# A change to a kernel

A Trainium2 kernel in raw Bass. Each change is traced through the code before it is run; then its result is given, and at the end why.

## The inputs

The reference program's inputs, by name, type and shape:

~~~text
x: float32 [4, 256, 128]
ctx_1024: float32 [4, 1601, 128]
mask_Bx1xSxS2_if1: int32 [4, 1, 256, 1601]
L0_xattn_Wqkv: float32 [384, 128]
L0_xattn_Wout: float32 [128, 128]
L0_xattn_b_out: float32 [128]
L0_xattn_Wgate: float32 [128, 128]
L0_xattn_b_gate: float32 [128]
L0_xattn_gamma: float32 [128]
L0_xattn_beta: float32 [128]
L0_ffn_weight: float32 [128, 128]
L0_ffn_aux_weight1: float32 [128, 128]
L0_ffn_aux_weight2: float32 [128, 128]
L0_ffn_bias: float32 [128]
L1_xattn_wq: float32 [128, 128]
L1_xattn_bq: float32 [128]
L1_xattn_wk: float32 [128, 128]
L1_xattn_bk: float32 [128]
L1_xattn_wv: float32 [128, 128]
L1_xattn_bv: float32 [128]
L1_xattn_wo: float32 [128, 128]
L1_xattn_bo: float32 [128]
L1_ffn_gate_W: float32 [128, 8]
L1_ffn_gate_b: float32 [8]
L1_ffn_expert_W: float32 [8, 128, 128]
L1_ffn_expert_b: float32 [8, 128]
~~~

## The kernel

This version passes the check below. Parts that the changes do not touch are left out, as marked.

~~~python
from contextlib import ExitStack, contextmanager
import concourse.bass as bass
from concourse import mybir
import numpy as np
NB, SQ, SK, D = 4, 256, 1601, 128
H, HD = 16, 8
E = 8
NT = NB * SQ
TS = 124
KT = (SK + TS - 1) // TS
LAST = SK - TS * (KT - 1)
ROWS = SK // KT
SKP = TS * KT
HG = 4
NG = H // HG
BASIS, WIN = 128, 12
TERMS = [(0, 0), (0, 1), (1, 0), (1, 1), (0, 2), (2, 0)]
# ... lines 18 to 26 left out
VC = HD + 1
# ... lines 28 to 42 left out
def stage(nc, G, carried=()):
    used = list(carried)
    def sem(name):
        used.append(nc.alloc_semaphore(name=f"{name}_again"))
        return used[-1]
    G["sem"] = sem
# ... lines 49 to 51 left out
CHUNKS = [(0, 1), (1, 5), (5, 9), (9, KT)]
NC = len(CHUNKS)
CHUNK_KEYS = [(TS * t0, min(TS * t1, SK)) for t0, t1 in CHUNKS]
LOW, HIGH = 6, 7
EPS = 1e-5
KEY_STEPS = [1 + (t1 - t0 + 1) // 2 for t0, t1 in CHUNKS]
LATE = ("wout", "wout_t", "wgate", "ffn_wt", "ffn_a1t", "ffn_a2", "L1_wq", "L1_wo")
COLUMNS = ("b_out", "b_gate", "b_ffn", "bq", "bk", "bv", "bo")
class SideBanks:
# ... lines 61 to 63 left out
    def fill(self, bank, *what):
        self.fillings[bank] += 1
        self.number[(bank, *what)] = self.fillings[bank]
        return self.fillings[bank]
# ... lines 68 to 74 stand in the diff
    if j == 0:
        first = {2: (0, 2), 8: (0, 3), 24: (1, 0), 28: (1, 1), 40: (1, 2), 46: (1, 3)}
    elif j < NB - 1:
        first = {at: (j + 1, n) for n, at in enumerate((10, 14, 20, 26) if j == 1 else (8, 12, 18, 26))}
    else:
        return None
    for at, (b, n) in first.items():
        if slot - at in KEY_OFFSETS[:key_steps(b, n)]:
# ... lines 83 to 95 stand in the diff
    return (34, 38, 42) if j == NB - 1 else (30, 34, 38) if j == NB else (26, 30, 34)
SPREAD_X_AT = ((0, 14), (0, 17))
QUERIES_AT = ((0, 15), (0, 18))
TURN_RSTD_AT = {(0, 22): 1, (1, 6): 2, (2, 6): 3}
CENTRE_X_AT = ((0, 20), (0, 34))
# ... lines 101 to 114 stand in the diff
    return range(first, first + ahead), range(first + ahead, first + ahead + after)
# ... lines 116 to 122 stand in the diff
def expert_at(j, slot):
    steps = (8, 10, 22, 24, 34, 38, 42, 46)
    return steps.index(slot) if j > NB and slot in steps else None
def main_path(nc, G):
    ps, checks = G["ps"], G["checks"]
    kst, qst, ident, ones_mean = G["k_side"], G["q_side"], G["ident"], G["ones_mean"]
    UB, NJ = KT * NG, 2 * NB
    with ExitStack() as ctx:
# ... lines 131 to 133 left out
        def sem(name):
            sems.append(nc.alloc_semaphore(name=name))
            return sems[-1]
# ... lines 137 to 140 left out
        def prob_slot(u):
            return u % 4 if u < WIDE_FROM * UB else (u - WIDE_FROM * UB) % 7
# ... lines 143 to 191 left out
        KW = max(k1 - k0 for k0, k1 in CHUNK_KEYS)
        k0_all, k1 = sb("k0", [128, 3, KW]), sb("k1", [128, 2, KW])
        ka, kb = k0_all[:, 0:2, :], k0_all[:, 2, :]
        kp0, kp1 = sb("k0_parts", [128, 2, 3, KW], BF16), sb("k1_parts", [128, 2, 3, KW], BF16)
        v1s = sb("v1", [128, 2, 4, H, VC])
        with ExitStack() as tables:
            k_table = tables.enter_context(nc.sbuf_tensor("k_table_sb", [128, 2 * SK], F32))
# ... lines 199 to 208 left out
        side = SideBanks()
        made, seen = ({bank: sem(f"side{bank}_{what}") for bank in (LOW, HIGH)} for what in ("filled", "read"))
        (x_in, xrest_in, xtok_in, xtok_rest_in, w0_in, beta_in, ident_in, wk1_in, q_tab_in, pick_in, q2_in, late_in, expert_in, r_out, r_in, rt_in, tok_all_in,
         v0_out, q0_out, q_in, k1_in, v1_in, shift_in, shift2_in, mask_in, out_sem) = (sem(n) for n in (
            "x_in", "x_rest_in", "x_tok_in", "x_tok_rest_in", "w0_in", "beta_in", "ident_in", "wk1_in", "q_tab_in", "pick_in", "q2_in", "late_in",
            "expert_in", "r_out", "r_in", "rt_in", "tok_all_in", "v0_out", "q0_out", "q_in", "k1_in", "v1_in", "shift_in", "shift2_in", "mask_in", "out_sem"))
        tok_in, ct_in = ([sem(f"{a}_in{n}") for n in range(NC)] for a in ("tok", "ct"))
        table_in = [sem(f"table_in{n}") for n in range(NC)]
        bias_in = [sem(f"bias_in{n}") for n in range(3)]
        k_in = [sem(f"k_in{n}") for n in range(NC)]
# ... lines 219 to 225 stand in the diff
            "xq_ready", "q_cosd", "q_sind", "q_full", "q_hi", "q_rest", "q_mid", "q_lo", "residual_added", "w_scaled"))
        (bn_done, aggr_done, var_done, rs_ready, cn_ready, r_spread, k0_full, hi0, rest0, mid0, lo0, rest1, mid1, lo1) = (sem(n) for n in (
            "bn_done", "aggr_done", "var_done", "rs_ready", "cn_ready", "r_spread", "k0_full", "hi0", "rest0", "mid0", "lo0",
            "rest1", "mid1", "lo1"))
        (scores_ready, probs_ready, probs_used, sums_copied, mask_seen, zeroed, den_ready, den_below, den_inside, batch_done,
         all_inside, checked) = (sem(n) for n in (
            "scores_ready", "probs_ready", "probs_used", "sums_copied", "mask_seen", "zeroed", "den_ready", "den_below", "den_inside",
            "batch_done", "all_inside", "checked"))
        (resid, post_aggr, post_var, post_normed, ffn_done, post_pow, o_diff, gated, q1_full, q1_hi, q1_rest, q1_mid, q1_lo, bz_summed,
         folds, gate_exp, gate_step, expert_sum) = (sem(n) for n in (
            "residual", "post_aggr", "post_var", "post_normed", "ffn_done", "post_pow", "o_diff", "gated", "q1_full", "q1_hi", "q1_rest",
            "q1_mid", "q1_lo", "bz_summed", "folds", "gate_exp", "gate_step", "expert_sum"))
        first_made, first_seen = sem("first_sample"), sem("first_maxima")
        (e_stats, e_aggr, e_var, gw_centred, last_made, last_scaled, last_sum, last_added, last_step, rank_step, prs_halved, comb_ready,
         comb_r_ready) = (sem(n) for n in (
            "e_stats", "e_aggr", "e_var", "gate_w_centred", "last_made", "last_scaled", "last_sum", "last_added", "last_step", "rank_step",
            "prs_halved", "comb_ready", "comb_r_ready"))
        y_done = [sem(f"y_done{t}") for t in range(TT)]
        least_ready, lowest_ready = sem("least_ready"), sem("lowest_ready")
        QL = 16 * len(TERMS)
# ... lines 246 to 268 left out
        def late_chunk(b, n):
            return NC * (b - LATE_FROM) + n
# ... lines 271 to 281 left out
        def tensor_program(pe):
# ... lines 283 to 304 left out
            def spread_rstd(bank, n):
                for t in range(*CHUNKS[n]):
                    r = rows_of(t)
                    at = TS * (t - CHUNKS[n][0])
# ... lines 309 to 342 left out
            def keys(b, n, k):
                (t0, t1), (k_0, k_1) = CHUNKS[n], CHUNK_KEYS[n]
                w = k_1 - k_0
                if k == 0:
                    pe.wait_ge(cn_ready, NC * b + n + 1)
# ... lines 348 to 371 left out
            def second_layer_keys(b, n, what):
                k_0, k_1 = CHUNK_KEYS[n]
                pe.wait_ge(ct_late_in, 16 * (b - LATE_FROM + 1))
                if "k1" in what:
                    fill(HIGH, "k1", b, n)
                    pe.matmul(ps[:, HIGH, 0:k_1 - k_0], wk1[:], ct[:, k_0:k_1], start=True, stop=True).then_inc(made[HIGH], 1)
                if "v1" in what:
                    fill(LOW, "v1", b, n)
                    one_layer_values(LOW, n, 1).then_inc(made[LOW], 1)
            def sample(j, c):
                if c == 0:
                    pe.wait_ge(q_in, QL * (j + 1))
                    if j < NB:
                        pe.wait_ge(k_in[0], QL * (j + 1))
                    else:
                        pe.wait_ge(k1_in, QL * (j - NB + 1))
# ... lines 388 to 412 left out
            def scores(u):
                j, t, g = u // UB, u % UB // NG, u % NG
                bias, n = j < NB, [t0 for t0, _ in CHUNKS].index(t) if t in [t0 for t0, _ in CHUNKS] else None
                width = rows_of(t)
                at = slice(TS * t, TS * t + width)
                if u >= 2:
                    pe.wait_ge(probs_ready, u - 1)
                if u % UB == 0:
# ... lines 421 to 428 stand in the diff
                    if t:
                        pe.wait_ge(far_k_in[(0, 1, 5).index(t)], 32)
                if bias and g == 0 and t % 2 == 0 and t:
                    pe.wait_ge(far_q_in[query_slot(j, run)], far_queries(j, run))
                    if run == 1:
                        pe.wait_ge(q2_in, QL * (j + 1))
                        pe.wait_ge(shift2_in, 32 * (j + 1))
                banks = (2 * (u % 2), 2 * (u % 2) + 1)
                for i in range(2):
                    for half, bank in enumerate(banks):
                        rows = slice(HALF * half, HALF * half + HALF)
                        last = pe.matmul(ps[0:width, bank, SQ * i:SQ * (i + 1)], kst[rows, j % 2, 2 * g + i, at],
                                         qst[rows, query_slot(j, run), 2 * g + i, :], start=i == 0, stop=True, skip_group_check=True)
                if bias:
                    for half, bank in enumerate(banks):
                        rows = slice(HALF * half, HALF * half + HALF)
                        last = pe.matmul(ps[0:width, bank, :].rearrange("p (i n) -> p i n", n=SQ)[:, :, first_near(run):first_near(run) + NEAR],
                                         G["bias_w"][rows, at], near[rows, t:t + 1, :].broadcast_to((HALF, 2, NEAR)),
                                         start=False, stop=True, skip_group_check=True)
                last.then_inc(scores_ready, 1)
            def values(u):
                j, t, g = u // UB, u % UB // NG, u % NG
# ... lines 451 to 458 left out
                if j >= NB and t == 0 and g == 0:
                    pe.wait_ge(v1_in, 16 * (j - NB + 1))
# ... lines 461 to 466 left out
                last.then_inc(probs_used, 1)
# ... lines 468 to 647 left out
            for u in range(0, NJ * UB, 2):
                j, pair = u // UB, u % UB // 2
# ... lines 650 to 678 left out
        def sync_program(sp):
# ... lines 680 to 685 left out
            def store_rstd(b):
                sp.wait_ge(rs_ready, b + NC)
                sp.dma_start(G["r_dram"][b].rearrange("(p t) -> p t", t=KT), rs_row[:]).then_inc(r_out, 16)
            def load_rstd(b):
                sp.wait_ge(r_out, 16 * b)
                sp.wait_ge(made[LOW], side.of(LOW, "k0", b - 1, NC - 1))
                sp.dma_start(cn[:], G["r_dram"][b:b + 1, 0:SK].broadcast_to((128, SK))).then_inc(r_in, 16)
# ... lines 693 to 697 left out
            def place_keys(b, n, which=(0, 1, 2)):
                c, s = NC * b + n, n % 2
                k_0, k_1 = CHUNK_KEYS[n]
                if n == 0 and b > 1:
                    sp.wait_ge(scores_ready, UB * (b - 1))
# ... lines 703 to 707 left out
            def load_queries_of(j):
# ... lines 709 to 712 left out
                if j > 1:
                    sp.wait_ge(scores_ready, UB * (j - 1))
                    sp.wait_ge(q_in, QL * j)
                place_queries(j, 0, q_in)
            def load_second_copy(j):
                sp.wait_ge(q2_in, QL * j)
                place_queries(j, 1, q2_in)
                place_far(j, 1)
                place_shift(j, 1, shift2_in)
            def place_queries(j, run, done):
                for r, (part, _) in enumerate(TERMS):
                    sp.dma_start(qst[r::HD, query_slot(j, run), :, :], qp[:, part, columns(j % NB)]).then_inc(done, 16)
            def place_far(j, run):
                slot, which = query_slot(j, run), run if j < NB else len(RUNS)
                if run > 1:
                    sp.wait_ge(scores_ready, UB * j + NG * RUNS[run - 2][1])
                for rows, part in ((slice(FAR[0], 128, HD), G["far_q"][which, 0]),
                                   (slice(FAR[1], MAIN_SHIFT_ROW, HD), G["far_q"][which, 1, 0:HD - 1]),
                                   (slice(HALF + FAR[1], HALF + MAIN_SHIFT_ROW, HD), G["far_q"][which, 1, HD:2 * HD - 1])):
                    sp.dma_start(qst[rows, slot, :, :], part.unsqueeze(1).broadcast_to((part.shape[0], H8, SQ))).then_inc(far_q_in[slot], 16)
            def load_second_keys(j, terms):
                b = j - NB
                if b == 0:
                    for s in range(2):
                        sp.wait_ge(k1_out[s], 16 * LATE_FROM * NC // 2)
# ... lines 738 to 752 stand in the diff
                if m >= 2:
                    sp.wait_ge(k1_late_out[s], 16 * (m // 2))
                    sp.wait_ge(v1_late_out[s], 16 * (m // 2))
                sp.wait_ge(seen[LOW], side.of(LOW, "v1", b, n))
                sp.dma_start(G["v_dram"][1, b, :, t0:t1], v1s[:, s, 0:t1 - t0]).then_inc(v1_late_out[s], 16)
                sp.wait_ge(lo1, NC * b + n + 1)
                sp.dma_start(G["k_dram"][1, b, :, :, k_0:k_1], kp1[:, s, :, 0:k_1 - k_0]).then_inc(k1_late_out[s], 16)
            def load_second_values(j):
                b = j - NB
                if b == 0:
# ... lines 763 to 771 stand in the diff
                sp.dma_start(v[:, j % 2], G["v_dram"][1, b]).then_inc(v1_in, 16)
            def load_shift(j):
                sp.wait_ge(seen[LOW], side.of(LOW, "maxima", j))
# ... lines 775 to 779 left out
            def store_output(b):
                if b:
                    sp.wait_ge(out_sem, 16 * TT * b)
                for t in range(TT):
                    sp.wait_ge(seen[LOW], side.of(LOW, "expert", b, t))
                    at = b * SQ + 128 * t
                    sp.dma_start(G["out"][at:at + 128], y[:, b % 2, t, :]).then_inc(out_sem, 16)
            def load_tables(n):
                k_0, k_1 = CHUNK_KEYS[n]
# ... lines 789 to 830 left out
            place_far(0, 6)
# ... lines 832 to 839 left out
            for j in range(1, NB - 1):
                place_far(j, 2)
                load_queries_of(j + 1)
                place_far(j + 1, 0)
                place_keys(j + 1, 0)
                place_far(j, 3)
                place_keys(j + 1, 1)
                place_far(j, 4)
                if j + 2 < NB:
                    store_rstd(j + 2)
                place_keys(j + 1, 2)
# ... lines 851 to 860 stand in the diff
                if j == NB - 1:
                    place_far(j, 2)
                    load_second_keys(j + 1, range(0, 3))
                    load_queries_of(j + 1)
                    place_far(j + 1, 0)
                    place_far(j, 3)
                    load_second_keys(j + 1, range(3, 5))
                    place_far(j, 4)
                    load_second_keys(j + 1, range(5, 6))
                    place_far(j, 5)
                    load_second_values(j + 1)
                    place_far(j, 6)
                else:
# ... lines 874 to 896 stand in the diff
            for s in range(2):
                sp.wait_ge(k0_out[s], 16 * NB * NC // 2)
            redo_of["SP"] = read_redo(sp)
        def stored(sp):
            sp.wait_ge(out_sem, 16 * TT * (NB - 1))
        def store_last(sp):
            stored(sp)
            for t in range(TT):
                at = (NB - 1) * SQ + 128 * t
                sp.wait_ge(y_done[t], 1)
                sp.dma_start(G["out"][at:at + 128], y[:, (NB - 1) % 2, t, :]).then_inc(out_sem, 16)
            sp.wait_ge(out_sem, 16 * TT * NB)
        def gpsimd_program(pool):
            def look_at_mask(i):
                if i:
                    pool.wait_ge(mask_seen, i)
                b, (c, k_0, k_1) = i // 4, MASK_PIECES[i % 4]
                pool.dma_start(mask_q[:, 0:k_1 - k_0], G["mask"][b, 128 * c:128 * c + 128, k_0:k_1]).then_inc(mask_in, 16)
            def norm_context(b, n):
                k_0, k_1 = CHUNK_KEYS[n]
# ... lines 917 to 919 left out
            def power_of(t0, t1):
                pool.wait_ge(var_done, 1 + CHUNKS.index((t0, t1)))
                pool.tensor_tensor(rs[0:TS, 0, t0:t1], rs[0:TS, 0, t0:t1], power[0:TS, t0:t1], ALU.pow).then_inc(rs_ready, 1)
            def power_of_rows(b):
                pool.wait_ge(var_done, b + NC)
# ... lines 925 to 929 left out
            def parts(b, n):
                c, s = NC * b + n, n % 2
                w = CHUNK_KEYS[n][1] - CHUNK_KEYS[n][0]
                if b < LATE_FROM:
                    pool.wait_ge(seen[HIGH], side.of(HIGH, "k1", b, n))
                    pool.tensor_tensor(k1[:, s, 0:w], k1[:, s, 0:w], kp1[:, s, 0, 0:w], ALU.subtract).then_inc(rest1, 1)
# ... lines 936 to 939 left out
                if b < LATE_FROM:
                    pool.wait_ge(mid1, c + 1)
                    pool.tensor_tensor(kp1[:, s, 2, 0:w], k1[:, s, 0:w], kp1[:, s, 1, 0:w], ALU.subtract).then_inc(lo1, 1)
                pool.wait_ge(mid0, c + 1)
                pool.tensor_tensor(kp0[:, s, 2, 0:w], ka[:, s, 0:w], kp0[:, s, 1, 0:w], ALU.subtract).then_inc(lo0, 1)
            def store_keys(b, n, which="kv"):
# ... lines 946 to 950 left out
                if "v" in which:
                    bank = last_values(b, n)
                    pool.wait_ge(seen[bank], side.of(bank, "v", b, n))
                    if b < LATE_FROM:
                        pool.dma_start(G["v_dram"][1, b, :, t0:t1], v1s[:, s, 0:t1 - t0]).then_inc(v1_out[s], 16)
# ... lines 956 to 958 left out
                if n == NC - 1:
                    pool.dma_start(G["v_dram"][0, b], v[:, b % 2]).then_inc(v0_out, 16)
# ... lines 961 to 996 left out
            def second_parts(n):
                w = CHUNK_KEYS[n][1] - CHUNK_KEYS[n][0]
                pool.wait_ge(seen[HIGH], side.of(HIGH, "k1", 0, n))
                pool.tensor_tensor(k1[:, n, 0:w], k1[:, n, 0:w], kp1[:, n, 0, 0:w], ALU.subtract).then_inc(rest1, 1)
# ... lines 1001 to 1003 left out
                pool.tensor_tensor(kp1[:, n, 2, 0:w], k1[:, n, 0:w], kp1[:, n, 1, 0:w], ALU.subtract).then_inc(lo1, 1)
# ... lines 1005 to 1029 left out
            for b in range(1, NB):
                for n in range(NC):
                    norm_context(b, n)
                for n in range(NC):
                    parts(b, n)
                    store_keys(b, n)
                    if b == 2 and n == 0:
                        look_at_mask(0)
# ... lines 1038 to 1044 left out
                if b > 1:
                    look_at_mask(b - 1)
# ... lines 1047 to 1049 left out
            for j in range(NB - 1, NJ - 1):
# ... lines 1051 to 1054 left out
                else:
                    post_power(2 * NB + j - NB - 1)
                for looks in looks_of(j):
                    for i in looks:
# ... lines 1059 to 1064 stand in the diff
        def scalar_program(act):
            def exp(u):
                rows = rows_of(u % UB // NG)
                act.wait_ge(scores_ready, u + 1)
                if u == WIDE_FROM * UB + 4:
                    act.wait_ge(lo0, NB * NC)
                if taken_ahead(u):
                    act.wait_ge(probs_used, taken_ahead(u))
# ... lines 1073 to 1075 left out
            def gate(b, k):
# ... lines 1077 to 1079 left out
                elif k == 2:
# ... lines 1081 to 1085 left out
            def second_keys(b, n):
# ... lines 1087 to 1093 left out
                act.wait_ge(made[HIGH], side.of(HIGH, "k1", b, n))
                act.activation(k1[:, s, 0:w], ps[:, HIGH, 0:w], ACT.Identity, bias=col["bk"])
                act.activation(kp1[:, s, 0, 0:w], ps[:, HIGH, 0:w], ACT.Identity, bias=col["bk"]).then_inc(seen[HIGH], 1)
            def middle_of_second(b, n):
# ... lines 1098 to 1100 left out
                act.activation(kp1[:, s, 1, 0:w], k1[:, s, 0:w], ACT.Copy).then_inc(mid1, 1)
# ... lines 1102 to 1122 left out
            def load_table(n):
                k_0, k_1 = CHUNK_KEYS[n]
# ... lines 1125 to 1128 left out
            def load_turned(b):
                bank = last_values(b - 1, NC - 1)
                act.wait_ge(made[bank], side.of(bank, "v", b - 1, NC - 1))
# ... lines 1132 to 1142 stand in the diff
                    act.dma_start(xtok[:, 2:XT, :], G["x_tok"][:, 2:XT, :]).then_inc(xtok_rest_in, 16)
                elif (j, i) == (0, 2):
                    load_table(3)
                elif (j, i) == (0, 3):
                    act.dma_start(x[:, SQ:NT], G["x_t"][:, SQ:NT]).then_inc(xrest_in, 16)
                elif (j, i) == (0, 4):
# ... lines 1149 to 1151 left out
                elif (j, i) == (0, 6):
                    load_token_rows(1)
                elif (j, i) == (0, 16):
                    load_turned(1)
                elif (j, i) == (0, 11):
                    place_far_keys(act, 1, 3)
                elif (j, i) == (0, 30):
                    act.dma_start(late_all[:], G["late"]).then_inc(late_in, 16)
                elif (j, i) == (0, 22):
                    load_token_rows(2)
                elif (j, i) in ((1, 2), (1, 36)):
# ... lines 1163 to 1170 stand in the diff
            act.dma_start(wvg_columns[:], G["wvg_columns"]).then_inc(beta_in, 16)
            act.dma_start(w0c[:, 4:6, :], G["wv_wk"]).then_inc(wk1_in, 16)
            act.preload_act_table(ACT.Exp)
# ... lines 1174 to 1177 left out
            act.dma_start(tok[:, CHUNKS[2][0]:KT, :].rearrange("p t d -> p (t d)"), G["ctx_first"][:, D * CHUNKS[2][0]:]).then_inc(tok_in[2], 16)
            act.dma_start(ct[:, CHUNK_KEYS[2][0]:SK], G["ctx_t"][0, :, CHUNK_KEYS[2][0]:SK]).then_inc(ct_in[2], 16)
# ... lines 1180 to 1212 left out
            act.wait_ge(probs_used, UB * NJ)
            act.wait_ge(made[HIGH], side.of(HIGH, "pick", NJ - 2))
# ... lines 1215 to 1232 left out
        def vector_program(dve):
# ... lines 1234 to 1337 left out
            def rotate_keys(b, n):
# ... lines 1339 to 1349 left out
                for to in range(0, 128, 32):
                    at = to ^ 32
# ... lines 1352 to 1354 left out
            def high_part(b, n):
# ... lines 1356 to 1358 left out
                dve.wait_ge(k_in[n2], QL * (b2 + 1))
# ... lines 1360 to 1367 left out
            def both_values(b, n, k):
                c, s = NC * b + n, n % 2
                t0, t1 = CHUNKS[n]
                if k == 0:
# ... lines 1372 to 1377 left out
                    if n == 0 and b > 1:
                        dve.wait_ge(probs_used, UB * (b - 1))
# ... lines 1380 to 1386 left out
                for p0, p1 in pieces:
                    r, nt = rows_of(p1 - 1), p1 - p0
                    at = 2 * D * (p0 - a0)
# ... lines 1390 to 1394 left out
            def first_layer_values(b, n):
                t0, t1 = CHUNKS[n]
                if n == 0:
                    dve.wait_ge(probs_used, UB * (b - 1))
                    dve.wait_ge(v0_out, 16 * (b - 1))
                dve.wait_ge(made[HIGH], side.of(HIGH, "v", b, n))
                for p0, p1 in ((t0, t1),) if t1 < KT else ((t0, KT - 1), (KT - 1, KT)):
                    r, nt = rows_of(p1 - 1), p1 - p0
                    at = D * (p0 - t0)
# ... lines 1404 to 1407 left out
            def second_layer_values(b, n):
                m, s = late_chunk(b, n), n % 2
                t0, t1 = CHUNKS[n]
                if m < 2:
                    dve.wait_ge(v1_out[s], 16 * LATE_FROM * NC // 2)
                else:
                    dve.wait_ge(v1_late_out[s], 16 * (m // 2))
                dve.wait_ge(made[LOW], side.of(LOW, "v1", b, n))
                for p0, p1 in ((t0, t1),) if t1 < KT else ((t0, KT - 1), (KT - 1, KT)):
                    r, nt = rows_of(p1 - 1), p1 - p0
                    at = D * (p0 - t0)
                    product = ps[0:r, LOW, at:at + D * nt].rearrange("p (t h d) -> p t h d", h=H, d=HD)
                    last = dve.tensor_copy(v1s[0:r, s, p0 - t0:p1 - t0, :, 0:HD], product)
                last.then_inc(seen[LOW], 1)
            def second_layer_keys(b, n):
                m, s = late_chunk(b, n), n % 2
                w = CHUNK_KEYS[n][1] - CHUNK_KEYS[n][0]
                if m < 2:
                    dve.wait_ge(k1_out[s], 16 * LATE_FROM * NC // 2)
                else:
                    dve.wait_ge(k1_late_out[s], 16 * (m // 2))
                    dve.wait_ge(lo1, NC * b + n - 1)
                dve.wait_ge(made[HIGH], side.of(HIGH, "k1", b, n))
                dve.tensor_scalar(k1[:, s, 0:w], ps[:, HIGH, 0:w], col["bk"], None, ALU.add)
                dve.tensor_scalar(kp1[:, s, 0, 0:w], ps[:, HIGH, 0:w], col["bk"], None, ALU.add).then_inc(seen[HIGH], 1)
            def second_layer_parts(b, n):
                c, s = NC * b + n, n % 2
                w = CHUNK_KEYS[n][1] - CHUNK_KEYS[n][0]
                dve.wait_ge(seen[HIGH], side.of(HIGH, "k1", b, n))
                dve.tensor_tensor(k1[:, s, 0:w], k1[:, s, 0:w], kp1[:, s, 0, 0:w], ALU.subtract).then_inc(rest1, 1)
                dve.wait_ge(rest1, c + 1)
                dve.tensor_copy(kp1[:, s, 1, 0:w], k1[:, s, 0:w]).then_inc(mid1, 1)
                dve.wait_ge(mid1, c + 1)
                dve.tensor_tensor(kp1[:, s, 2, 0:w], k1[:, s, 0:w], kp1[:, s, 1, 0:w], ALU.subtract).then_inc(lo1, 1)
            def keys(b, n):
# ... lines 1443 to 1454 left out
            def look_at_mask(i):
                _, k_0, k_1 = MASK_PIECES[i % 4]
                dve.wait_ge(mask_in, 16 * (i + 1))
                at = 2 * NB + i
                dve.tensor_reduce(checks[:, at:at + 1], mask_q[:, 0:k_1 - k_0], AX.X, ALU.min, apply_absolute_value=True)\
                   .then_inc(mask_seen, 1)
# ... lines 1461 to 1474 left out
            def copy_sums(j):
                if j:
                    dve.wait_ge(made[HIGH], side.of(HIGH, "pick", j - 1))
                for n in range(2 if j < NJ - 1 else 1):
                    dve.wait_ge(probs_used, UB * (j + 1) - 2 + 2 * n)
# ... lines 1480 to 1523 left out
            def post_norm(b, k, what):
# ... lines 1525 to 1535 left out
                dve.wait_ge(made[HIGH], side.of(HIGH, what, b))
# ... lines 1537 to 1539 left out
                dve.wait_ge(seen[HIGH], side.of(HIGH, what, b))
# ... lines 1541 to 1567 left out
            def query_high(b):
# ... lines 1569 to 1571 left out
                dve.wait_ge(q_in, QL * (b + 1))
                dve.wait_ge(q2_in, QL * (b + 1))
# ... lines 1574 to 1597 left out
            def centre_experts():
                dve.wait_ge(made[LOW], side.of(LOW, "gate_w"))
                dve.tensor_copy(gw[:], ps[:, LOW, 0:E]).then_inc(seen[LOW], 1)
                for i, bank in enumerate((HIGH, LOW)):
                    dve.wait_ge(made[bank], side.of(bank, "expert_w", i))
                    dve.tensor_copy(ew[:, 4 * i:4 * i + 4, :].rearrange("p e d -> p (e d)"), ps[:, bank, :]).then_inc(seen[bank], 1)
                for i, bank in enumerate((HIGH, LOW)):
                    dve.wait_ge(seen[bank], side.of(bank, "expert_w", i))
                dve.sem_inc(gw_centred, 1)
# ... lines 1607 to 1613 stand in the diff
                dve.wait_ge(post_pow, 2 * NB + b + 1)
                for t in range(TT):
                    last = dve.scalar_tensor_tensor(out=es[:, t, :], in0=ps[:, LOW, E * t:E * t + E], scalar=prs[:, t:t + 1], in1=gbias[:],
# ... lines 1617 to 1624 left out
                if later:
                    second_layer_keys(*later)
                    second_layer_values(*later)
# ... lines 1628 to 1749 left out
            def least_of_checks():
                dve.wait_ge(checked, NJ)
# ... lines 1752 to 1825 left out
            for j in range(1, NB - 1):
# ... lines 1827 to 1849 left out
                for i in looks_of(j)[1]:
                    look_at_mask(i)
# ... lines 1852 to 1854 left out
            for j in range(NB - 1, NJ):
# ... lines 1856 to 1859 left out
                looks = [i for part in looks_of(j) for i in part]
                if looks:
                    look_at_mask(looks[0])
# ... lines 1863 to 1866 left out
                else:
                    project(j - NB - 1)
                    token_norm(j - NB - 1)
# ... lines 1870 to 1908 stand in the diff
            token_norm(NB - 1)
            check_finite(NJ - 1)
            least_of_checks()
# ... lines 1912 to 1923 left out
def load_keys(eng, G, layer, b, slot, done, terms=range(len(TERMS)), keys=(0, SK)):
    kd = G["k_dram"][layer, b].rearrange("(i h) s k -> i s h k", h=H8)
    for n in terms:
        eng.dma_start(G["k_side"][n::HD, slot, :, keys[0]:keys[1]], kd[:, TERMS[n][1], :, keys[0]:keys[1]]).then_inc(done, 16)
def layer_norm_x(nc, G, tag, src, dst):
    ps, ones_mean = G["ps"], G["ones_mean"]
    HALF, PER = NT // 2, NT // 256
    with ExitStack() as ctx:
        sq = ctx.enter_context(nc.sbuf_tensor(f"ln_sq_{tag}", [128, NT], F32))
        rstd = ctx.enter_context(nc.sbuf_tensor(f"ln_rstd_{tag}", [128, 2 * PER], F32))
        sems = [G["sem"](f"{n}_{tag}") for n in
# ... lines 1935 to 1978 left out
def reload(nc, G, x, loads):
    with stage(nc, G):
        loaded, filled = G["sem"]("reloaded"), G["sem"]("refilled")
# ... lines 1982 to 2003 left out
def queries_again(nc, G, xn):
    ps = G["ps"]
    with ExitStack() as ctx:
        q = ctx.enter_context(nc.sbuf_tensor("q_full_redo", [128, NT], F32))
        qp = ctx.enter_context(nc.sbuf_tensor("q_parts_redo", [128, 3, NT], BF16))
        q_ready, q_full, hi, rest, mid, lo, stored = (G["sem"](n) for n in (
# ... lines 2010 to 2020 left out
        def _(pe):
            for n in range(2):
                pe.matmul(ps[:, n, :], G["later"]["wq"], xn[:, half(n)], start=True, stop=True).then_inc(q_ready, 1)
# ... lines 2024 to 2033 left out
                dve.tensor_scalar(q[:, half(n)], ps[:, n, :], G["later"]["bq"], float(np.float32(1.0 / np.sqrt(HD))),
                                  ALU.add, ALU.mult).then_inc(q_full, 1)
# ... lines 2036 to 2041 left out
def attention_full_maximum(nc, G, layer, att):
    ps = G["ps"]
    bias = layer == 0
    with ExitStack() as ctx:
        def sb(name, shape, dt=F32):
            return ctx.enter_context(nc.sbuf_tensor(f"{name}_redo{layer}", shape, dt))
        def sem(name):
            return G["sem"](f"{name}_redo_{layer}")
# ... lines 2050 to 2059 left out
        (k_in, q_in, v_in, v_tile, zero_rows, max_ready, max_done, max_turned, shift_hi, shift_ready,
         shift_in, scores_ready, probs_ready, probs_masked, probs_used, acc_ready, acc_copied, picked, den_ready,
         batch_done, init, v_slot_free, sides_ready, scratch_free) = (sem(n) for n in (
# ... lines 2063 to 2065 left out
        if not bias:
# ... lines 2067 to 2074 left out
            one_ready, vsum_turned, vsum_ready = sem("one_ready"), sem("vsum_turned"), sem("vsum_ready")
            ones_mean = G["ones_mean"]
            mask_in, mask_ready, any_ready, none_ready, neg_ready, neg_done, any_turned, any_bc, num_ready, den_fixed, num_fixed = (
                sem(n) for n in ("mask_in", "mask_ready", "any_ready", "none_ready", "neg_ready", "neg_done",
# ... lines 2079 to 2083 left out
        def _(sp):
            sp.wait_ge(init, n_init)
            def batch(b, prefetch):
# ... lines 2087 to 2092 left out
                sp.dma_start(v[:, 0:KT - 1], G["v_dram"][layer, b][:, 0:KT - 1]).then_inc(v_in, 16)
                sp.dma_start(v[0:LAST, KT - 1], G["v_dram"][layer, b][0:LAST, KT - 1]).then_inc(v_in, 16)
                if not bias:
# ... lines 2096 to 2098 left out
                    sp.dma_start(mk[0:LAST, KT - 1, :], G["mask_t"][b][SK - LAST:SK]).then_inc(mask_in, 16)
# ... lines 2100 to 2113 left out
        def _(pool):
# ... lines 2115 to 2117 left out
            with pool.Fori(0, NB) as b:
                with pool.Fori(0, KT // 2) as i:
                    for s in range(2):
                        pool.wait_ge(v_in, 32 * (b + 1))
                        pool.wait_ge(probs_used, NG * KT * b + NG)
                        pool.wait_ge(probs_used, NG * (KT * b + 2 * i + s) + 1)
# ... lines 2124 to 2342 left out
            G["sem"](n) for n in
# ... lines 2344 to 2388 left out
        prod, hidden0, hidden1, tanh_done = (G["sem"](n) for n in ("prod", "hidden0", "hidden1", "tanh"))
# ... lines 2390 to 2420 left out
        v_full, prod = (G["sem"](n) for n in ("v_full", "o1_ps"))
# ... lines 2422 to 2436 left out
def experts(nc, G, x, xn, ew):
    ps = G["ps"]
    TT = NT // 128
    with ExitStack() as ctx:
        def sb(name, shape, dt=F32):
            return ctx.enter_context(nc.sbuf_tensor(f"{name}_again", shape, dt))
        def sem(name):
            return G["sem"](name)
# ... lines 2445 to 2638 left out
def shape_constants():
# ... lines 2640 to 2647 left out
    def resize(n):
        at = (np.arange(n) + 0.5) * BASIS / n - 0.5
# ... lines 2650 to 2660 left out
    for t in range(KT):
        k0, k1 = TS * t, min(TS * t + TS, SK)
# ... lines 2663 to 2681 left out
    for run, (t0, t1) in enumerate(RUNS):
# ... lines 2683 to 2685 left out
        n0 = first_near(run)
        side = np.where(q < n0, -1.0, np.where(q >= n0 + NEAR, 1.0, 0.0))
# ... lines 2688 to 2719 left out
    half = HD // 2
# ... lines 2721 to 2740 left out
    side, group = side_order(), group_order()
# ... lines 2742 to 2767 left out
def kernel(**inputs):
# ... lines 2769 to 2773 left out
    G = {k: nc.dram_tensor(f"in_{k}", a.shape, mybir.dt.from_np(a.dtype), kind="ExternalInput").ap()
         for k, a in arrays.items()}
    for k in ("bias_q", "bias_k", "near_q", "far_q", "far_k"):
        G[k] = G[k].bitcast(BF16)
# ... lines 2778 to 2780 left out
    G["v_dram"] = nc.dram_tensor("v_scratch", (2, NB, 128, KT, H, VC), F32).ap()
# ... lines 2782 to 2785 left out
~~~

## The check

Each version is built for the chip and then run in the instruction-level simulator with its race detector on. The run must end, and the outputs must be finite and agree with the reference within bounds. A version can fail by a data race, a semaphore race, a deadlock, NaN or inf, wrong values, a read of memory that it has not written, or a refusal by the build. The simulator fills memory that was never written with NaN and refuses most reads of bytes that still belong to an earlier tile.

## Change 1, to the kernel above

~~~diff
--- before.py
+++ after.py
@@ -68,7 +68,9 @@
     def of(self, bank, *what):
         return self.number[(bank, *what)]
 KEY_OFFSETS = (0, 3, 5)
-LATE_FROM = 2
+LATE_FROM = 3
+LATE_CHUNKS = {NB + 1: (2, 3)}
+LATE_LOADS = ((3, 0, NC),)
 def key_steps(b, n):
     return KEY_STEPS[n] if b < LATE_FROM else 2
 def keys_at(j, slot):
@@ -83,13 +85,16 @@
             return b, n, KEY_OFFSETS.index(slot - at)
     return None
 def second_keys_at(j, slot):
-    chunks = {NB: {32: (4, "k1v1"), 36: (5, "k1"), 40: (5, "v1"), 48: (6, "k1"), 50: (6, "v1")},
-              NB + 1: {14: (3, "k1"), 16: (3, "v1"), 28: (4, "k1v1"), 32: (5, "k1"), 36: (5, "v1"), 48: (6, "k1"), 50: (6, "v1")},
-              NB + 2: {14: (3, "k1"), 16: (3, "v1")}}
-    if slot not in chunks.get(j, {}):
+    if j == NB:
+        steps = {32: (0, "k1v1"), 36: (1, "k1"), 40: (1, "v1")}
+    elif j in LATE_CHUNKS:
+        steps = {at: (LATE_CHUNKS[j][i // 2], ("k1", "v1")[i % 2]) for i, at in enumerate((14, 16, 28, 32, 40, 44)) if i // 2 < len(LATE_CHUNKS[j])}
+    else:
+        steps = {}
+    if slot not in steps:
         return None
-    m, what = chunks[j][slot]
-    return *divmod((j - NB + 1) * NC + m, NC), what
+    m, what = steps[slot]
+    return *divmod(NC * LATE_FROM + m, NC), what
 def sample_at(j):
     if j < NB - 1:
         return (33, 35, 37) if j else (35, 37, 39)
@@ -101,14 +106,13 @@
 FOLD_AT = ((1, 7), (1, 8), (1, 9))
 WIDE_FROM = NB - 1
 VALUES_AT = {NB - 1: (2, 0, 3, 3, 0, 3, 3, 0, 3, 1, 3, 0, 3, 1, 3, 3, 3, 1, 3, 1, 3, 2, 2, 2, 2, 2),
-             NB: (2, 0, 3, 3, 0, 3, 3, 0, 3, 1, 3, 0, 3, 1, 3, 2, 2, 2, 2, 2, 1, 1, 3, 2, 3, 4),
-             NB + 1: (2, 0, 3, 3, 1, 0, 3, 2, 1, 3, 3, 2, 2, 2, 2, 2, 1, 1, 1, 2, 3, 2, 3, 2, 2, 4),
-             NB + 2: (2, 0, 3, 3, 1, 0, 3, 2, 1, 3, 3, 2, 3, 1, 3, 1, 3, 0, 3, 1, 3, 1, 3, 1, 3, 3)}
+             NB: (2, 0, 3, 3, 1, 3, 2, 1, 3, 2, 2, 1, 3, 2, 2, 2, 2, 2, 1, 2, 1, 1, 3, 1, 3, 4),
+             NB + 1: (2, 0, 3, 3, 1, 1, 3, 1, 1, 3, 3, 2, 2, 2, 2, 2, 1, 1, 3, 1, 3, 1, 3, 1, 3, 4)}
 def values_at(j, pair):
     if j < WIDE_FROM:
         return 2
-    return VALUES_AT.get(j, (2, 0, 3, 3, 1, 0, 3, 3, 3, 2, 2, 1, 3, 1, 3, 1, 3, 0, 3, 1, 3, 1, 3, 1, 3, 3))[pair]
-LOOKS = {1: (0, 1), 2: (0, 1), NB - 1: (1, 2), NB: (1, 3), NB + 1: (1, 3), NB + 2: (1, 2)}
+    return VALUES_AT.get(j, (2, 0, 3, 3, 1, 0, 3, 3, 3, 2, 2, 2, 2, 1, 3, 1, 3, 0, 3, 1, 3, 1, 3, 1, 3, 3))[pair]
+LOOKS = {1: (0, 1), 2: (0, 1), NB - 1: (1, 2), NB: (1, 2), NB + 1: (1, 2), NB + 2: (1, 2), NB + 3: (1, 1)}
 def looks_of(j):
     first = sum(sum(LOOKS[i]) for i in LOOKS if i < j)
     ahead, after = LOOKS.get(j, (0, 0))
@@ -116,7 +120,7 @@
 def gate_at(j, slot):
     if not 1 <= j <= NB:
         return None
-    steps = (38, 40, 43, 45, 48) if j < NB - 1 else (8, 14, 18, 22, 26)
+    steps = (38, 40, 43, 46, 49) if j < NB - 1 else (8, 14, 18, 22, 26)
     return steps.index(slot) if slot in steps else None
 CENTRE_EXPERTS_AT = ((NB, 42), (NB, 46))
 SCALED_LAST = (0, 1, 4, 5, 2, 3, 6, 7)
@@ -219,7 +223,7 @@
         far_k_in, far_q_in = ([sem(f"far_{a}_in{n}") for n in range(4)] for a in "kq")
         k0_out, k1_out, v1_out, k1_late_out, v1_late_out = ([sem(f"{a}_out{s}") for s in range(2)]
                                                             for a in ("k0", "k1", "v1", "k1_late", "v1_late"))
-        ct_late_in, k1_rest_in = sem("ct_late_in"), sem("k1_rest_in")
+        ct_late_in = sem("ct_late_in")
         (ones_set, power_set, stats_set, values_set, x_stats, x_aggr, x_var, x_pow, spread, qa_ps, qa_scaled, xq_ready, rot_a, rot_b,
          q_full, q_hi, q_rest, q_mid, q_lo, plus, w_scaled) = (sem(n) for n in (
             "ones_set", "power_set", "stats_set", "values_set", "x_stats", "x_aggr", "x_var", "x_pow", "x_spread", "qa_ps", "qa_scaled",
@@ -421,8 +425,6 @@
                     pe.wait_ge(shift_in, 32 * (j + 1))
                 if bias and n and g == 0:
                     pe.wait_ge(k_in[n], QL * (j + 1))
-                if j >= NB + LATE_FROM and (t, g) == (CHUNKS[3][0], 0):
-                    pe.wait_ge(k1_rest_in, QL * (j - NB - LATE_FROM + 1))
                 run = t // 2
                 if u < UB and g == 0 and t in (0, 1, 5):
                     pe.wait_ge(bias_in[(0, 1, 5).index(t)], 32)
@@ -738,15 +740,21 @@
                 else:
                     sp.wait_ge(k1_in, QL * b)
                 load_keys(sp, G, 1, b, j % 2, k1_in, terms)
-            def load_late_keys(j, half):
-                b = j - NB
-                sp.wait_ge(k1_in, QL * (b + half))
-                if half and b > LATE_FROM:
-                    sp.wait_ge(k1_rest_in, QL * (b - LATE_FROM))
-                for s in range(2):
-                    sp.wait_ge(k1_late_out[s], 16 * (2 * (b - LATE_FROM) + max(half, 1 - s) + 1))
-                cut = CHUNK_KEYS[3][0]
-                load_keys(sp, G, 1, b, j % 2, (k1_in, k1_rest_in)[half], keys=((0, cut), (cut, SK))[half])
+            def load_late_keys(i):
+                b, n0, n1 = LATE_LOADS[i]
+                sp.wait_ge(k1_in, QL * b)
+                for n in range(n0, n1):
+                    m = late_chunk(b, n)
+                    sp.wait_ge(k1_late_out[m % 2], 16 * (m // 2 + 1))
+                load_keys(sp, G, 1, b, (NB + b) % 2, k1_in, keys=(CHUNK_KEYS[n0][0], CHUNK_KEYS[n1 - 1][1]))
+            def load_late_values(b, n0, n1):
+                for n in range(n0, n1):
+                    m = late_chunk(b, n)
+                    sp.wait_ge(v1_late_out[m % 2], 16 * (m // 2 + 1))
+                sp.wait_ge(probs_used, UB * (NB + b - 1))
+                sp.wait_ge(v1_in, 16 * b)
+                t0, t1 = CHUNKS[n0][0], CHUNKS[n1 - 1][1]
+                sp.dma_start(v[:, b % 2, t0:t1], G["v_dram"][1, b, :, t0:t1]).then_inc(v1_in, 16)
             def store_late(b, n):
                 m, s = late_chunk(b, n), n % 2
                 (t0, t1), (k_0, k_1) = CHUNKS[n], CHUNK_KEYS[n]
@@ -763,9 +771,6 @@
                     for s in range(2):
                         sp.wait_ge(v1_out[s], 16 * LATE_FROM * NC // 2)
                     sp.wait_ge(v0_out, 16 * NB)
-                if b >= LATE_FROM:
-                    for s in range(2):
-                        sp.wait_ge(v1_late_out[s], 16 * 2 * (b - LATE_FROM + 1))
                 sp.wait_ge(probs_used, UB * (j - 1))
                 if b:
                     sp.wait_ge(v1_in, 16 * b)
@@ -851,10 +856,10 @@
                 if j + 2 < NB:
                     load_rstd_tiles(j + 2)
                 place_far(j, 5)
+                place_far(j, 6)
                 place_keys(j + 1, 3)
                 if j + 2 < NB:
                     load_rstd(j + 2)
-                place_far(j, 6)
                 load_shift(j + 1)
                 load_second_copy(j + 1)
             for j in range(NB - 1, NJ - 1):
@@ -874,23 +879,20 @@
                     load_queries_of(j + 1)
                     if j == NB:
                         place_far(j + 1, 0)
-                    if j == NB:
+                    if j + 1 < NJ - 1:
                         load_second_keys(j + 1, range(len(TERMS)))
+                        load_second_values(j + 1)
+                        store_late(3, 2 * (j - NB))
                     else:
-                        store_late(j - NB + 1, 2)
-                        load_late_keys(j + 1, 0)
-                        store_late(j - NB + 1, 3)
-                        load_late_keys(j + 1, 1)
-                    load_second_values(j + 1)
-                    if j < NJ - 2:
-                        store_late(j - NB + 2, 0)
+                        load_late_keys(0)
+                        load_late_values(3, 0, NC)
                 if j == NB - 1:
                     for dst, src in ((ew, G["expert_w"]), (gw, G["gate_w"]), (gbias, G["gate_b"].broadcast_to((128, E))),
                                      (eb, G["expert_b"]), (lower, G["lower_index"])):
                         sp.dma_start(dst[:], src).then_inc(expert_in, 16)
                 load_shift(j + 1)
                 if NB <= j < NJ - 2:
-                    store_late(j - NB + 2, 1)
+                    store_late(3, 2 * (j - NB) + 1)
                 if j > NB:
                     store_output(j - NB - 1)
             store_output(NB - 2)
@@ -1059,6 +1061,7 @@
                         if i + 1 < 4 * NB:
                             look_at_mask(i + 1)
             post_power(3 * NB - 2)
+            look_at_mask(looks_of(NJ - 1)[0][0] + 1)
             post_power(3 * NB - 1)
             rank_last()
             redo_of["POOL"] = read_redo(pool)
@@ -1132,11 +1135,7 @@
                 for n, (k_0, k_1) in ((0, (0, CHUNK_KEYS[1][1])), (2, (CHUNK_KEYS[2][0], SK))):
                     act.dma_start(ct[:, k_0:k_1], G["ctx_t"][b, :, k_0:k_1]).then_inc(ct_in[n], 16)
             def load_turned_again(b):
-                if b > LATE_FROM:
-                    act.wait_ge(made[HIGH], side.of(HIGH, "k1", b - 1, NC - 1))
-                    act.wait_ge(made[LOW], side.of(LOW, "v1", b - 1, NC - 1))
-                else:
-                    act.wait_ge(made[HIGH], side.of(HIGH, "v", NB - 1, NC - 1))
+                act.wait_ge(made[HIGH], side.of(HIGH, "v", NB - 1, NC - 1))
                 act.dma_start(ct[:], G["ctx_t"][b]).then_inc(ct_late_in, 16)
             def load_bulk(j, i):
                 if (j, i) == (0, 1):
@@ -1163,8 +1162,8 @@
                     load_turned(2 if i == 2 else 3)
                 elif (j, i) == (1, 15):
                     load_token_rows(3)
-                elif (j, i) in ((NB - 1, 12), (NB + 1, 19)):
-                    load_turned_again(LATE_FROM + (j > NB))
+                elif (j, i) in ((NB - 1, 46),):
+                    load_turned_again(LATE_FROM)
             act.dma_start(w0_gb, G["w0_gb"]).then_inc(w0_in, 16)
             act.dma_start(G["centre_ident"][:], G["centre_ident_in"]).then_inc(ident_in, 16)
             act.dma_start(q_table[:], G["q_table"]).then_inc(q_tab_in, 16)
@@ -1607,7 +1606,7 @@
             def choose(b):
                 def bc(a, shape):
                     return a.broadcast_to(shape)
-                later = (b + LATE_FROM, NC - 1) if b + LATE_FROM < NB else None
+                later = divmod(NC * LATE_FROM + LATE_CHUNKS[NB + b + 1][0], NC) if NB + b + 1 in LATE_CHUNKS else None
                 first = GATE_STEPS * b
                 S3, S4 = (128, TT, E), (128, TT, E, E)
                 dve.wait_ge(made[LOW], side.of(LOW, "gate", b))
@@ -1870,39 +1869,45 @@
                     choose(j - NB - 1)
                     copy_factors(j - NB - 1)
                     add_bias(j - NB - 1)
-                    if j < NJ - 1:
-                        second_layer_parts(j - NB + 1, 3)
-                if looks:
+                    if j in LATE_CHUNKS:
+                        second_layer_parts(*divmod(NC * LATE_FROM + LATE_CHUNKS[j][0], NC))
+                if j == NJ - 1:
                     look_at_mask(looks[1])
-                later = j - NB + 2 if NB <= j < NJ - 2 else None
+                later = [divmod(NC * LATE_FROM + m, NC) for m in LATE_CHUNKS.get(j, ())]
                 if j < NJ - 1:
                     sample_maxima(j + 1, 0)
-                    if later:
-                        second_layer_keys(later, 0)
-                        second_layer_values(later, 0)
-                        second_layer_parts(later, 0)
+                    if j == NB:
+                        second_layer_keys(LATE_FROM, 0)
+                        second_layer_values(LATE_FROM, 0)
+                        second_layer_parts(LATE_FROM, 0)
+                    elif later:
+                        second_layer_keys(*later[1])
                     sample_maxima(j + 1, 1)
-                    if later:
-                        second_layer_keys(later, 1)
+                    if j == NB:
+                        second_layer_keys(LATE_FROM, 1)
+                    elif later:
+                        second_layer_values(*later[1])
                     make_shift(j + 1)
-                    if later:
-                        second_layer_values(later, 1)
-                        second_layer_parts(later, 1)
-                    look_at_mask(looks[2])
+                    if j == NB:
+                        second_layer_values(LATE_FROM, 1)
+                        second_layer_parts(LATE_FROM, 1)
+                    elif later:
+                        second_layer_parts(*later[1])
+                    look_at_mask(looks[1])
                 if j == NB:
                     centre_experts()
                 if j > NB:
                     weigh(j - NB - 1, 0)
-                if len(looks) > 3:
-                    look_at_mask(looks[3])
+                if later[2:]:
+                    second_layer_keys(*later[2])
+                    second_layer_values(*later[2])
                 if j > NB:
                     weigh(j - NB - 1, 1)
-                if later:
-                    second_layer_keys(later, 2)
-                    second_layer_values(later, 2)
                 copy_sums(j)
-                if later:
-                    second_layer_parts(later, 2)
+                if later[2:]:
+                    second_layer_parts(*later[2])
+                if j < NJ - 1:
+                    look_at_mask(looks[2])
             take_sums(NJ - 1)
             check_range(NJ - 1)
             project(NB - 1)
~~~

### Trace

1. Hunks in order.
 - `LATE_FROM` goes from 2 to 3, with new `LATE_CHUNKS = {5: (2, 3)}` and `LATE_LOADS = ((3, 0, 4),)`.
 - `second_keys_at`: slots for banks HIGH (k1) and LOW (v1).
 - `VALUES_AT`, the default row and `LOOKS`: values per pair, mask pieces.
 - `gate_at`: 45, 48 become 46, 49.
 - `k1_rest_in` is removed with its wait in `scores`.
 - `load_late_keys` and `load_late_values` are new or rewritten: `kst`/`k_side` slot, `v` slot, `k1_in`, `v1_in`.
 - `load_second_values`: late waits removed.
 - SP loops: `place_far(j, 6)` moves up; new order of late stores and loads.
 - Pool: one extra `look_at_mask`.
 - ACT: `load_turned_again` moves to (3, 46), only for batch 3.
 - DVE: `choose` and the second-half loop are reordered.

2. Constants. KT = 13, UB = 52, NC = 4, NB = 4, NJ = 8. Now only batch 3 is late, and m = `NC * (b - LATE_FROM) + n` is 0..3. `second_keys_at(4)`: 32 (3,0) k1v1, 36 (3,1) k1, 40 (3,1) v1. For j = 5, `i // 2 < 2` keeps 14 (3,2) k1, 16 v1, 28 (3,3) k1, 32 v1. All four chunks have both products once.

3. Does DVE consume in the order PE fills? j = 4: `sample_at` gives 30, 34, 38, so PE gives sample, k1v1 of chunk 0, sample, k1 of chunk 1, the turned maxima (for `make_shift`), v1 of chunk 1. DVE does `sample_maxima(5, 0)`, keys 0, values 0, parts 0, `sample_maxima(5, 1)`, keys 1, `make_shift`, values 1. These match. j = 5: `sample_at` gives 26, 30, 34; PE gives k1 (14), v1 (16), sample, k1 (28), sample, v1 (32), the turned maxima. DVE takes (3,2) inside `choose(0)`, since `LATE_CHUNKS[NB + 0 + 1][0]` is 2, then maxima, `later[1]` = (3,3) keys, maxima, values, `make_shift`. No inversion appears. `later[2:]` is empty on every trip, so those branches never run.

4. Staging reuse in k1, kp1, v1s. m < 2 waits `k1_out[s], 16 * LATE_FROM * NC // 2` = 96. Twelve early chunks split over two s give six increments each, 96 exactly; v1_out likewise. m = 2 waits `k1_late_out[0] >= 16` and `lo1 >= 13`; m = 3 waits `k1_late_out[1] >= 16` and `lo1 >= 14`. Batch 3's parts raise rest1, mid1 and lo1 from 12 to 16 in chunk order, so `rest1, c + 1` is 13..16. Same-engine reads each follow a wait.

5. Are the late stores reached without a cycle? SP at j = 4: queries, keys and values for 5, `store_late(3, 0)`, `load_shift(5)`, `store_late(3, 1)`. Parts 0 come before `make_shift(5)` on DVE, parts 1 after, which matches. At j = 5: keys and values for 6, `store_late(3, 2)`, `load_shift(6)`, `store_late(3, 3)`. Parts (3,2) follow `add_bias` and precede the maxima; parts (3,3) follow `make_shift(6)`. The DVE wait for chunk 2 needs store (3,0), from j = 4, and chunk 3 needs store (3,1), also from j = 4. Closed.

6. `load_late_keys(0)` at j = 6: b = 3, waits `k1_in >= QL*3`. Loads for 4, 5 and 6 give three times QL. k1_late_out waits are 16, 16, 32, 32 for m = 0..3; two stores per s give 32. The slot is (4+3) % 2 = 1, last used by j = 5. Nothing in the function waits for those scores. Does anything before it? `load_queries_of(7)` does: `sp.wait_ge(scores_ready, UB * (j - 1))` = 52*6, on the same SP sequence. Key range is (0, SK), so the removed k1_rest_in guard has no remaining partial load: `sample` waits k1_in QL*4.

7. `load_late_values(3, 0, 4)`: v1_late_out 16 and 32 per s, `probs_used >= 52*6`, `v1_in >= 48`. Prior v1_in increments are for 4, 5, 6, so 48; after it 64, and `values(7)` needs 16*4. Slot `b % 2` = 1 = 7 % 2. The waits removed from `load_second_values` belonged to b >= LATE_FROM; now that function sees b = 0..2 only, and its b == 0 wait of 96 on v1_out covers batches 0..2.

8. ct. `load_turned_again(3)` waits `made[HIGH]` of ("v", 3, 3). Batch 3 takes two key steps, the second being v, so no earlier PE read of ct remains. PE waits `ct_late_in, 16 * (3 - 3 + 1)`, one DMA of 16. Needed first at (4, 32); issue at (3, 46) is earlier.

9. Batch 2 now takes KEY_STEPS (2, 3, 3, 3) in j = 1 from 10, 14, 20, 26: slots 10,13; 14,17,19; 20,23,25; 26,29,31. No collision between them, nor with the samples at 33, 35, 37. `load_turned(3)` at (1, 36) follows 31. `both_values` has an `n == 0 and b > 1` branch on probs_used; whether v0_out is also waited there stands in left-out lines, as do the bodies of DVE `keys` and the batch loop.

10. Value counts. Row NB sums 2,2,5,8,9,12,14,15,18,20,22,23,26,28,30,32,34,36,37,39,40,41,44,45,48,52; row NB+1 ends 45,48,52; the default ends 46,49,52. All have 26 entries. The lag 2(p+1) minus the sum stays 0..3; the old NB+1 row reached 4 at pair 18 (38 against 34). So seven probability slots are not pressed harder.

11. Masks. LOOKS totals 1+1+3+3+3+3+2 = 16 = 4*NB. Pool issues 0, 1, 2 early, then 3..5, 6..8, 9..11, 12..14, and after `post_power(10)` piece 14+1 = 15. Piece i waits `mask_seen, i`. DVE at j = 7: look 14 at the top, then token_norm(2) and `choose(2)` (needs post_pow 11, from post_power(10)), then look 15. Pool's piece 14 waits look 13, at the end of DVE j = 6, after `copy_sums`. Piece 15 waits only look 14, already done before post_power(10) can finish. post_power(11) serves the later `token_norm(3)`. No cycle. j = 3: look 4 now follows `copy_sums(3)`, whose own printed waits are for PE.

12. `place_far(j, 6)` now holds SP until scores slot 40 of j before `place_keys(j + 1, 3)`. Could `sample(j+1)` at 33..37 need chunk 3? Its printed wait is `k_in[0]`; lines 388 to 412 are left out. In the second layer the old code let samples run with no k1_rest_in wait, that semaphore covering exactly chunk 3, and the diff removes no such wait from `sample`; so chunk 3 is not read there. Scores first need `k_in[3]` at j+1. `high_part` needs k_in[3] of batch j+1 only for batch j+2, one j later. The far-query sequence per slot is unchanged.

13. The gate shift by one slot in j = 1, 2 (46, 49) meets no printed occupant; the DVE order there is left out.

14. Weighing. Every printed count balances. The riskiest new access is the batch-3 key load over slot 1 of the key buffer, closed by `sp.wait_ge(scores_ready, UB * (j - 1))` in `load_queries_of`. The remaining doubt is batch 2's passage through left-out lines and the SP hold in step 12. A pass is forecast.

Verdict before the run: it passes the check (chance of passing: 80 in 100).

### Result

The version passed the check.

## Why change 1 passed

A near version deadlocked:

~~~text
DeadlockException: Deadlock detected!
simulate(): machine quiescent with 48 timeline(s) still parked — deadlock:
  core 0 I-5559: parked on SemWait { wait: SyncWait { sync_type: semaphore, id: 103, ant_name: Some("side7_read"), wait_mode: sem_ge_imm, wait_value: Some(86), wait_reg: None }, receive_overhead_ns: 29 }
  core 0 I-6231: parked on SemWait { wait: SyncWait { sync_type: semaphore, id: 102, ant_name: Some("side6_read"), wait_mode: sem_ge_imm, wait_value: Some(102), wait_reg: None }, receive_overhead_ns: 0 }
[cut]
~~~

From that version to this one:

~~~diff
--- before.py
+++ after.py
@@ -1062,4 +1062,5 @@
                             look_at_mask(i + 1)
             post_power(3 * NB - 2)
+            look_at_mask(looks_of(NJ - 1)[0][0] + 1)
             post_power(3 * NB - 1)
             rank_last()
~~~

The part that the near version breaks is the mask count. `LOOKS` now gives `NB + 3: (1, 1)`, so `looks_of(7)` holds pieces 14 and 15, and the Vector queue reads both at j = 7. The Pool queue loads pieces 0, 1, 2 early; its loop over j = 3..6 loads `i + 1` for i = 2..13, which is 3..14. Only `look_at_mask(looks_of(NJ - 1)[0][0] + 1)` loads piece 15, and it is that call which brings `mask_in` to 256.

The near version lacks just that line. Its Vector queue runs `look_at_mask(looks[1])` with i = 15 and waits `dve.wait_ge(mask_in, 16 * (i + 1))`, 256, while `mask_in` ends at 240. Everything behind it, from the rest of j = 7 on, stops. The message prints waits on `side7_read` >= 86 and `side6_read` >= 102, the read counts of banks HIGH and LOW; they are likely waits for Vector reads queued behind the mask. The mask wait itself is not among the printed lines, so the tie rests on the one-line difference.

The rule comes from the code: each look needs its own 16 increments. With the line, `pool.wait_ge(mask_seen, i)` at i = 15 needs only look 14, at the top of j = 7, so no cycle forms.

On a chip. No chip run of this version is shown, and a pass in the simulator leaves that open.

The trace in hindsight. The forecast was right. Step 11 decided it: it counted 16 looks, the Pool loads up to 14 and "after `post_power(10)` piece 14+1 = 15", the line that the near version lacks. It did not say that without it `mask_in` stops at 240 against 256. Step 11's order of `post_power(10)` against look 14 rested partly on unseen bodies of `token_norm` and `post_power`; step 8's "the second being v", step 12's slot 40, and steps 9 and 13 rested on left-out lines too. The pass settles the doubts on batch 2 and on the SP hold of `place_far(j, 6)` for the simulator's schedule.

To carry over. When a change redistributes work over loop trips between a loading queue and a consuming queue, list the indices that each side issues to the last trip; a loader that runs one index ahead and ends a trip earlier may need an extra load after its loop.
